# Start-up load order, second early weight tile, and rescheduling of the A/B transposes and the low-rank mix in the conditional LoRA kernel

A Trainium2 kernel in raw Bass, reviewed for correctness before it was run.

## The reference

~~~python
import numpy as np
import jax
import jax.numpy as jnp
def _softmax(x, axis=-1):
    return jax.nn.softmax(x, axis=axis)
def _gelu(x):
    return jax.nn.gelu(x, approximate=True)
def _silu(x):
    return jax.nn.silu(x)
def _sigmoid(x):
    return jax.nn.sigmoid(x)
def _layernorm(x, axis=-1, eps=1e-05):
    m = jnp.mean(x, axis=axis, keepdims=True)
    v = jnp.var(x, axis=axis, keepdims=True)
    return (x - m) / jnp.sqrt(v + eps)
def _scatter_add(tgt, idx, src, axis=0):
    return tgt.at[idx].add(src)
def _segment_sum(src, seg, n):
    return jax.ops.segment_sum(src, seg, n)
kernel_name = 'mk_cond_resid_d2_seqx_r2_7e80f1'
def setup_inputs(seed: int=0):
    np.random.seed(seed)
    _w = jnp.asarray
    def _rec_inputs():
        import jax
        import jax.numpy as jnp
        _rk = jax.random.key(seed)
        x = -7.109e-05 + 0.9999 * jax.random.normal(jax.random.fold_in(_rk, 1), (64, 128, 2048), jnp.float32)
        _lenS = 128 - jax.random.randint(jax.random.fold_in(_rk, 7), (64,), 0, max(1, 128 // 4) + 1, jnp.int32)
        _lenS2 = 128 - jax.random.randint(jax.random.fold_in(_rk, 8), (64,), 0, max(1, 128 // 4) + 1, jnp.int32)
        itok_B_0_15 = jax.random.randint(jax.random.fold_in(_rk, 11), (64,), 0, 16, jnp.int32)
        itok_B_4_50 = jax.random.randint(jax.random.fold_in(_rk, 12), (64,), 4, 51, jnp.int32)
        return (x, itok_B_0_15, itok_B_4_50)
    x, itok_B_0_15, itok_B_4_50 = _rec_inputs()
    def _L0_cond_setup():
        import jax, jax.numpy as jnp
        import numpy as np
        NUM_CONDITIONS = 16
        IN_CH = 128
        OUT_CH = 128
        B = 64
        T = 2048
        key = jax.random.key(seed)
        k_x, k_w, k_c = jax.random.split(key, 3)
        x = jax.random.normal(k_x, (B, IN_CH, T), dtype=jnp.float32)
        bound = float(np.sqrt(6.0 / IN_CH))
        weights = jax.random.uniform(k_w, (NUM_CONDITIONS, IN_CH, OUT_CH), dtype=jnp.float32, minval=-bound, maxval=bound)
        condition = jax.random.randint(k_c, (B,), 0, NUM_CONDITIONS, dtype=jnp.int64)
        return {'x': x, 'weights': weights, 'condition': condition}
    _L0_cond_all = _L0_cond_setup()
    _L0_cond_in = {k: v for k, v in _L0_cond_all.items() if k in ('weights',)}
    del _L0_cond_all
    def _L1_cond_setup():
        import jax, jax.numpy as jnp
        import numpy as np
        RANK = 16
        ALPHA = 16.0
        SCALING = ALPHA / RANK
        key = jax.random.key(seed)
        k1, k2, k3, k4 = jax.random.split(key, 4)
        batch, n_tok, d_in, d_out, n_adapters, rank = (8, 1024, 2048, 2048, 64, RANK)
        x = jax.random.normal(k1, (batch, n_tok, d_in), dtype=jnp.float32)
        A = jax.random.normal(k2, (n_adapters, d_out, rank), dtype=jnp.float32) * 0.02
        B = jax.random.normal(k3, (n_adapters, rank, d_in), dtype=jnp.float32)
        adapter_ids = jax.random.randint(k4, (batch,), 0, n_adapters, dtype=jnp.int32)
        return {'x': x, 'A': A, 'B': B, 'adapter_ids': adapter_ids}
    _L1_cond_all = _L1_cond_setup()
    _L1_cond_in = {k: v for k, v in _L1_cond_all.items() if k in ('A', 'B')}
    del _L1_cond_all
    return {'x': x, 'itok_B_0_15': itok_B_0_15, 'itok_B_4_50': itok_B_4_50, 'L0_cond_weights': _L0_cond_in['weights'], 'L1_cond_A': _L1_cond_in['A'], 'L1_cond_B': _L1_cond_in['B']}
def reference(x, itok_B_0_15, itok_B_4_50, L0_cond_weights, L1_cond_A, L1_cond_B):
    import jax
    import jax.numpy as jnp
    def _L0_cond_ref(x, weights, condition):
        import jax, jax.numpy as jnp
        import numpy as np
        NUM_CONDITIONS = 16
        IN_CH = 128
        OUT_CH = 128
        B = 64
        T = 2048
        W = weights[condition]
        return jnp.einsum('bct,bcd->bdt', x, W)
    def _L1_cond_ref(x, A, B, adapter_ids):
        import jax, jax.numpy as jnp
        import numpy as np
        RANK = 16
        ALPHA = 16.0
        SCALING = ALPHA / RANK
        B_req = B[adapter_ids]
        A_req = A[adapter_ids]
        Bx = jnp.einsum('bni,bri->bnr', x, B_req)
        out = jnp.einsum('bnr,bor->bno', Bx, A_req)
        return out * SCALING
    x = x + _L0_cond_ref(x, L0_cond_weights, itok_B_0_15)
    x = x + _L1_cond_ref(x, L1_cond_A, L1_cond_B, itok_B_4_50)
    return x
_drawn_inputs = setup_inputs
def setup_inputs(seed=0):
    import zlib
    import numpy as np
    out = dict(_drawn_inputs(seed))
    spreads = {}
    factors = {}
    for name, (base, spread) in spreads.items():
        noise = np.random.default_rng([zlib.crc32(name.encode()), seed]).standard_normal(out[name].shape)
        drawn = base * np.exp(spread * noise) if base else spread * noise
        out[name] = jnp.asarray(drawn.astype(out[name].dtype))
    for name, factor in factors.items():
        out[name] = (out[name] * factor).astype(out[name].dtype)
    return out
~~~

## The kernel before

This version passed the check below.

~~~python
from contextlib import ExitStack
import concourse.bass as bass
from concourse import mybir
F32 = mybir.dt.float32
F32R = mybir.dt.float32r
I32 = mybir.dt.int32
ALU = mybir.AluOpType
AX = mybir.AxisListType
P = 128
BATCHES, CHANNELS, TIME = 64, 128, 2048
CONDITIONS = 16
RANK = 16
HL = 2 * RANK
UNIT = 512
UNITS = TIME // UNIT
CHUNKS = UNIT // P
GROUPS = P // 32
BLOCK = 32
STRIDE = TIME // BLOCK
BODY = 4
TURNS = BATCHES // BODY
SLOTS = BODY * UNITS
AHEAD = 2
BEHIND = UNITS
LAG = 2
A_PARTS = 4
A_BLOCKS = STRIDE // A_PARTS
def live(count):
    return not (isinstance(count, int) and count <= 0)
def cond_lora_residual(nc, x, cond_ids, adapter_ids, weights, lora_a, lora_b, out):
    a_dram = lora_a.rearrange("n (p j) r -> n p (j r)", j=STRIDE)
    b_dram = lora_b.rearrange("n r (u g j) -> n g r u j", u=UNITS, g=P // BLOCK)
    with ExitStack() as ctx:
        def sbuf(name, shape, dtype=F32):
            return ctx.enter_context(nc.sbuf_tensor(name, shape, dtype))
        def psum(name):
            return ctx.enter_context(nc.psum_tensor(name, [P, UNIT], F32))
        def sem(name):
            return ctx.enter_context(nc.semaphore(name))
        ident = sbuf("ident", [P, P])
        w_all = sbuf("w_all", [P, CONDITIONS, P])
        ids = sbuf("ids", [1, 2, BATCHES], I32)
        x_in = [sbuf(f"x_in{k}", [P, TIME]) for k in range(BODY)]
        x_out = [sbuf(f"x_out{k}", [P, TIME]) for k in range(BODY)]
        a_raw = [sbuf(f"a_raw{i}", [P, STRIDE, RANK]) for i in range(2)]
        b_raw = [sbuf(f"b_raw{i}", [P, UNITS, P]) for i in range(2)]
        xt_hi = [sbuf(f"xt_hi{u}", [P, UNIT], F32R) for u in range(UNITS)]
        xt_lo = [sbuf(f"xt_lo{u}", [P, UNIT], F32R) for u in range(UNITS)]
        a_hl = [sbuf(f"a_hl{i}", [P, STRIDE, HL], F32R) for i in range(2)]
        at_part = [sbuf(f"at_part{i}", [P, A_BLOCKS, BLOCK]) for i in range(2)]
        at = [sbuf(f"at{i}", [P, TIME], F32R) for i in range(2)]
        bt = [sbuf(f"bt{i}", [P, UNITS * CHUNKS, HL], F32R) for i in range(2)]
        b_pair = sbuf("b_pair", [P, UNITS * CHUNKS, BLOCK])
        w_first = sbuf("w_first", [P, P])
        m_sel = [sbuf(f"m_sel{k}", [P, P]) for k in range(BODY)]
        y_t = sbuf("y_t", [P, P])
        y_rows = [sbuf(f"y_rows{i}", [P, P]) for i in range(2)]
        g = [sbuf(f"g{i}", [P, P], F32R) for i in range(2)]
        t_bank = [psum(f"t_bank{i}") for i in range(2)]
        f_bank = [psum(f"f_bank{u}") for u in range(UNITS)]
        y_bank = [psum(f"y_bank{i}") for i in range(2)]
        y_ps = [y_bank[i][0:HL, 0:P] for i in range(2)]
        e_ps = [y_bank[i][:, P:2 * P] for i in range(2)]
        g_ps = [y_bank[i][:, 2 * P:3 * P] for i in range(2)]
        ids_in = sem("ids_in")
        w_in = sem("w_in")
        w_first_in = sem("w_first_in")
        first_loaded = [sem(f"first_loaded{n}") for n in range(2 * UNITS)]
        x_loaded = [sem(f"x_loaded{k}") for k in range(BODY)]
        a_loaded = [sem(f"a_loaded{i}") for i in range(2)]
        b_loaded = [sem(f"b_loaded{i}") for i in range(2)]
        stored = [sem(f"stored{k}") for k in range(BODY)]
        ident_zeroed = sem("ident_zeroed")
        zeroed = sem("zeroed")
        ident_made = sem("ident_made")
        t_done = sem("t_done")
        hi_done = sem("hi_done")
        lo_done = sem("lo_done")
        y_done = sem("y_done")
        f_done = sem("f_done")
        evacuated = sem("evacuated")
        first_a_rounded = sem("first_a_rounded")
        first_a_split = sem("first_a_split")
        a_rounded = sem("a_rounded")
        a_split = sem("a_split")
        m_picked = sem("m_picked")
        y_copied = sem("y_copied")
        e_done = sem("e_done")
        rows_copied = sem("rows_copied")
        g_done = sem("g_done")
        g_rounded = sem("g_rounded")
        g_split = sem("g_split")
        b_rounded = sem("b_rounded")
        b_split = sem("b_split")
        first_b_rounded = sem("first_b_rounded")
        first_b_split = sem("first_b_split")
        b_turned = sem("b_turned")
        a_turned = sem("a_turned")
        at_made = sem("at_made")
        def a_half(k):
            js = slice(STRIDE // 2 * (k % 2), STRIDE // 2 * (k % 2 + 1))
            return a_raw[k // 2][:, js, :], a_hl[k // 2][:, js, 0:RANK], a_hl[k // 2][:, js, RANK:HL]
        block = ctx.enter_context(nc.Block())
        @block.sync
        def _(sp):
            def load_x(q, k):
                sp.dma_start(x_in[k][:], x[BODY * q + k]).then_inc(x_loaded[k], 16)
            def load_a(k, adapter):
                for copy in range(2):
                    at_partition = 2 * BLOCK * (k % 2) + BLOCK * copy
                    sp.dma_start(a_raw[k // 2][at_partition:at_partition + BLOCK].rearrange("p j r -> p (j r)"),
                                 a_dram[adapter]).then_inc(a_loaded[k // 2], 16)
            def load_b(k, adapter):
                sp.dma_start(b_raw[k // 2][k % 2::2], b_dram[adapter]).then_inc(b_loaded[k // 2], 16)
            def adapter_of(batch):
                return sp.value_load(ids[0:1, 1, bass.ds(batch, 1)], min_val=0,
                                     max_val=lora_a.shape[0] - 1)
            def load_first(n):
                b, cols = n // UNITS, slice(n % UNITS * UNIT, (n % UNITS + 1) * UNIT)
                sp.dma_start(x_in[b][:, cols], x[b, :, cols]).then_inc(first_loaded[n], 16)
            load_first(0)
            sp.dma_start(ids[0:1, 0, :], cond_ids).then_inc(ids_in, 16)
            sp.dma_start(ids[0:1, 1, :], adapter_ids).then_inc(ids_in, 16)
            load_first(1)
            sp.wait_ge(ids_in, 32)
            adapters = [adapter_of(0), adapter_of(1)]
            load_b(0, adapters[0])
            load_b(1, adapters[1])
            load_first(2)
            load_first(3)
            cond = sp.value_load(ids[0:1, 0, 0:1], min_val=0, max_val=CONDITIONS - 1)
            sp.dma_start(w_first[:], weights[cond]).then_inc(w_first_in, 16)
            load_first(4)
            load_a(0, adapters[0])
            load_a(1, adapters[1])
            load_first(5)
            load_first(6)
            load_first(7)
            sp.dma_start(w_all[:], weights.rearrange("m c d -> c m d")).then_inc(w_in, 16)
            load_x(0, 2)
            for k in (2, 3):
                adapter = adapter_of(k)
                load_b(k, adapter)
                load_a(k, adapter)
            def turn(q, last):
                for k in range(BODY):
                    b = BODY * q + k
                    if not last:
                        adapter = adapter_of(b + BODY)
                        if not live(b):
                            sp.wait_ge(first_a_split, 2)
                        elif k % 2 == 0:
                            sp.wait_ge(a_split, b)
                        load_a(k, adapter)
                        sp.wait_ge(b_turned, BODY // 2 * q + k // 2 + 1)
                        load_b(k, adapter)
                    if not last or k == 0:
                        if live(UNITS * b):
                            sp.wait_ge(f_done, UNITS * b)
                        if k == 0:
                            load_x(q, BODY - 1)
                        else:
                            load_x(q + 1, k - 1)
                    if live(b):
                        sp.wait_ge(evacuated, UNITS * b)
                        sp.dma_start(out[b - 1], x_out[(k - 1) % BODY][:]).then_inc(stored[(k - 1) % BODY], 16)
            turn(0, False)
            with sp.Fori(1, TURNS - 1) as q:
                turn(q, False)
            turn(TURNS - 1, True)
            for u in range(UNITS):
                sp.wait_ge(evacuated, UNITS * (BATCHES - 1) + u + 1)
                sp.dma_start(out[BATCHES - 1, :, UNIT * u:UNIT * (u + 1)],
                             x_out[BODY - 1][:, UNIT * u:UNIT * (u + 1)]).then_inc(stored[BODY - 1], 16)
            for k in range(BODY):
                sp.wait_ge(stored[k], 16 * (TURNS if k < BODY - 1 else TURNS - 1 + UNITS))
        @block.gpsimd
        def _(pool):
            nc.gpsimd.memset(ident[:], 0.0).then_inc(ident_zeroed, 1)
            pool.wait_ge(ident_zeroed, 1)
            nc.gpsimd.affine_select(out=ident[:], in_=ident[:], compare_op=ALU.not_equal, fill=1.0, base=0,
                                    pattern=[[-1, P]], channel_multiplier=1).then_inc(ident_made, 1)
            def split_a(k, n):
                raw, hi, lo = a_half(k)
                nc.gpsimd.tensor_copy(hi, raw).then_inc(a_rounded, 1)
                pool.wait_ge(a_rounded, n - 1)
                nc.gpsimd.tensor_tensor(lo, raw, hi, ALU.subtract).then_inc(a_split, 1)
            def split_b(k, b):
                turned = b_pair[:, :, k % 2::2]
                hi, lo = bt[k % 2][:, :, 0:RANK], bt[k % 2][:, :, RANK:HL]
                nc.gpsimd.tensor_copy(hi, turned).then_inc(b_rounded, 1)
                pool.wait_ge(b_rounded, b - 1)
                nc.gpsimd.tensor_tensor(lo, turned, hi, ALU.subtract).then_inc(b_split, 1)
            def pick_m(k, b):
                cond = pool.value_load(ids[0:1, 0, bass.ds(b, 1)], min_val=0, max_val=CONDITIONS - 1)
                nc.gpsimd.tensor_tensor(m_sel[k][:], w_all[:, cond, :], ident[:], ALU.add).then_inc(m_picked, 1)
            pool.wait_ge(ids_in, 32)
            pool.wait_ge(w_first_in, 16)
            pool.wait_ge(ident_made, 1)
            nc.gpsimd.tensor_tensor(m_sel[0][:], w_first[:], ident[:], ALU.add).then_inc(m_picked, 1)
            pool.wait_ge(w_in, 16)
            def turn(q, last):
                for k in range(BODY):
                    b = BODY * q + k
                    splits = not last or k < BODY - 2
                    ka, qa = (k + 2) % BODY, q + (k + 2) // BODY
                    if splits and k % 2 == 0:
                        if live(2 * b):
                            pool.wait_ge(a_turned, 2 * b)
                        pool.wait_ge(a_loaded[ka // 2], 64 * (qa + 1))
                    if not last or k < BODY - 1:
                        if live(UNITS * (b - 2)):
                            pool.wait_ge(f_done, UNITS * (b - 2))
                        if live(UNITS * b):
                            pool.wait_ge(y_done, UNITS * b)
                            pool.wait_ge(b_turned, BODY // 2 * q + (k + 1) // 2 + 1)
                        pick_m((k + 1) % BODY, b + 1)
                        if live(b):
                            split_b((k + 1) % BODY, b + 1)
                    if splits:
                        split_a(ka, b + 2)
            turn(0, False)
            with pool.Fori(1, TURNS - 1) as q:
                turn(q, False)
            turn(TURNS - 1, True)
        @block.scalar
        def _(act):
            def round_unit(s, u):
                i = (u + AHEAD) % UNITS
                act.wait_ge(t_done, s + AHEAD + 1)
                if live(s + AHEAD + 1 - UNITS):
                    act.wait_ge(y_done, s + AHEAD + 1 - UNITS)
                nc.scalar.copy(xt_hi[i][:], t_bank[u % 2][:]).then_inc(hi_done, 1)
            def evacuate(k, u, count):
                act.wait_ge(f_done, count)
                nc.scalar.copy(x_out[k][:, UNIT * u:UNIT * (u + 1)], f_bank[u][:]).then_inc(evacuated, 1)
            def place_at(k, part):
                first = A_BLOCKS * (2 * (k % 2) + part)
                to = at[k // 2][:].rearrange("m (p j) -> m j p", j=STRIDE)[:, first:first + A_BLOCKS, :]
                nc.scalar.copy(to, at_part[part][:]).then_inc(at_made, 1)
            for s in range(-AHEAD, AHEAD):
                round_unit(s, s % UNITS)
            act.wait_ge(a_loaded[0], 64)
            for h in range(2):
                raw, hi, _ = a_half(h)
                nc.scalar.copy(hi, raw).then_inc(first_a_rounded, 1)
            for h in range(2):
                round_unit(AHEAD + h, AHEAD + h)
                for part in range(2):
                    act.wait_ge(a_turned, 2 * h + part + 1)
                    place_at(h, part)
            def turn(q, first, last):
                for k in range(1 if first else 0, BODY):
                    b = BODY * q + k
                    for u in range(UNITS):
                        s = SLOTS * q + UNITS * k + u
                        if not (last and UNITS * k + u + AHEAD >= SLOTS):
                            round_unit(s, u)
                        f = (UNITS * k + u - BEHIND - LAG) % SLOTS
                        if not (first and UNITS * k + u < BEHIND + LAG):
                            if f % UNITS == 0:
                                used = q if UNITS * k + u >= BEHIND + LAG else q - 1
                                if live(used):
                                    act.wait_ge(stored[f // UNITS], 16 * used)
                            evacuate(f // UNITS, f % UNITS, s - BEHIND - LAG + 1)
                        if u in (2, 3) and not (last and k == BODY - 1):
                            act.wait_ge(a_turned, 2 * b + 1 + u)
                            if u == 2 and k % 2 and live(UNITS * (b - 1)):
                                act.wait_ge(f_done, UNITS * (b - 1))
                            place_at((k + 1) % BODY, u - 2)
            turn(0, True, False)
            with act.Fori(1, TURNS - 1) as q:
                turn(q, False, False)
            turn(TURNS - 1, False, True)
            for n in range(UNITS * BATCHES - BEHIND - LAG, UNITS * BATCHES):
                if n % UNITS == 0:
                    act.wait_ge(stored[BODY - 1], 16 * (TURNS - 1))
                evacuate(n % SLOTS // UNITS, n % UNITS, n + 1)
        @block.vector
        def _(dve):
            def rest_of_unit(s, u):
                i = (u + AHEAD) % UNITS
                dve.wait_ge(hi_done, s + AHEAD + 1)
                nc.vector.tensor_tensor(xt_lo[i][:], t_bank[u % 2][:], xt_hi[i][:], ALU.subtract).then_inc(lo_done, 1)
            def turn_b(i):
                chunks = b_raw[i][:].rearrange("p u (i c) -> p u c i", c=CHUNKS)
                nc.vector.transpose(b_pair[:].rearrange("p (u c) i -> p u c i", u=UNITS), chunks).then_inc(b_turned, 1)
            def turn_a(k, part):
                first = A_BLOCKS * (2 * (k % 2) + part)
                nc.vector.transpose(at_part[part][:], a_hl[k // 2][:, first:first + A_BLOCKS, :].bitcast(F32)).then_inc(a_turned, 1)
            def copy_y(k, b):
                dve.wait_ge(y_done, UNITS * b)
                nc.vector.tensor_copy(y_t[0:HL, :], y_ps[(k - 1) % 2]).then_inc(y_copied, 1)
            def make_rows(k, b):
                i = (k - 1) % 2
                dve.wait_ge(e_done, b)
                halves = e_ps[i][:, 0:HL].rearrange("c (n h r) -> c n r h", n=1, h=2).to_broadcast([P, 4, RANK, 2])
                rows = y_rows[i][:, 4 * RANK * i:4 * RANK * (i + 1)].rearrange("c (n r) -> c n r", r=RANK)
                nc.vector.tensor_reduce(rows, halves, AX.X, ALU.add).then_inc(rows_copied, 1)
            def make_g(k, b):
                i = (k - 1) % 2
                dve.wait_ge(g_done, b)
                if live(UNITS * (b - 2)):
                    dve.wait_ge(f_done, UNITS * (b - 2))
                nc.vector.tensor_copy(g[i][:], g_ps[i]).then_inc(g_rounded, 1)
                dve.wait_ge(g_rounded, b)
                lo = slice(4 * RANK * i + HL, 4 * RANK * (i + 1))
                nc.vector.tensor_tensor(g[i][lo, :], g_ps[i][lo, :], g[i][lo, :], ALU.subtract).then_inc(g_split, 1)
            dve.wait_ge(ident_made, 1)
            nc.vector.memset(y_t[:], 0.0).then_inc(zeroed, 1)
            nc.vector.memset(y_rows[0][:], 0.0).then_inc(zeroed, 1)
            nc.vector.memset(y_rows[1][:], 0.0).then_inc(zeroed, 1)
            rest_of_unit(-2, UNITS - 2)
            dve.wait_ge(b_loaded[0], 2 * 16)
            turn_b(0)
            rest_of_unit(-1, UNITS - 1)
            dve.wait_ge(b_turned, 1)
            for k in range(2):
                turned = b_pair[:, :, k::2]
                nc.vector.tensor_copy(bt[k][:, :, 0:RANK], turned).then_inc(first_b_rounded, 1)
                dve.wait_ge(first_b_rounded, k + 1)
                nc.vector.tensor_tensor(bt[k][:, :, RANK:HL], turned, bt[k][:, :, 0:RANK],
                                        ALU.subtract).then_inc(first_b_split, 1)
                rest_of_unit(k, k)
            for h in range(2):
                dve.wait_ge(first_a_rounded, h + 1)
                raw, hi, lo = a_half(h)
                nc.vector.tensor_tensor(lo, raw, hi, ALU.subtract).then_inc(first_a_split, 1)
            for h in range(2):
                rest_of_unit(AHEAD + h, AHEAD + h)
                if h == 0:
                    dve.wait_ge(first_a_split, 2)
                for part in range(2):
                    if h:
                        dve.wait_ge(at_made, part + 1)
                    turn_a(h, part)
            dve.wait_ge(b_loaded[1], 2 * 16)
            dve.wait_ge(first_b_split, 2)
            turn_b(1)
            dve.wait_ge(zeroed, 3)
            def turn(q, first, last):
                for k in range(1 if first else 0, BODY):
                    b = BODY * q + k
                    for u in range(UNITS):
                        s = SLOTS * q + UNITS * k + u
                        if u == 0:
                            copy_y(k, b)
                        if u == 1:
                            make_g(k, b)
                        if not (last and UNITS * k + u + AHEAD >= SLOTS):
                            rest_of_unit(s, u)
                        if u == 0:
                            make_rows(k, b)
                        if u in (1, 2) and not (last and k == BODY - 1):
                            if u == 1 and live(b):
                                dve.wait_ge(a_split, b)
                            if live(2 * b + u):
                                dve.wait_ge(at_made, 2 * b + u)
                            turn_a((k + 1) % BODY, u - 1)
                        if u == 3 and k % 2 == 0 and not (last and k == BODY - 2):
                            i, qi = (k // 2 + 1) % 2, q + (k + 2) // BODY
                            dve.wait_ge(b_loaded[i], 2 * 16 * (qi + 1))
                            dve.wait_ge(b_split, b)
                            turn_b(i)
            turn(0, True, False)
            with dve.Fori(1, TURNS - 1) as q:
                turn(q, False, False)
            turn(TURNS - 1, False, True)
            copy_y(0, BATCHES)
            make_rows(0, BATCHES)
            make_g(0, BATCHES)
        @block.tensor
        def _(pe):
            def transpose_unit(s, position, turn_of_x):
                k, u = position // UNITS % BODY, position % UNITS
                loads = turn_of_x + 1 - (k < 2)
                if not live(loads):
                    pe.wait_ge(first_loaded[UNITS * k + u], 16)
                elif u == 0:
                    pe.wait_ge(x_loaded[k], 16 * loads)
                if live(s + AHEAD - 1):
                    pe.wait_ge(lo_done, s + AHEAD - 1)
                for c in range(CHUNKS):
                    columns = x_in[k][:, UNIT * u + c:UNIT * (u + 1):CHUNKS]
                    last = nc.tensor.transpose(t_bank[u % 2][:, P * c:P * (c + 1)], columns, ident[:])
                last.then_inc(t_done, 1)
            def y_unit(k, u, s, b):
                pe.wait_ge(lo_done, s + 1)
                if u == 0:
                    if isinstance(b, int) and b < 2:
                        pe.wait_ge(first_b_split, b + 1)
                    else:
                        pe.wait_ge(b_split, b - 1)
                for c in range(CHUNKS):
                    for half in (xt_hi, xt_lo):
                        last = nc.tensor.matmul(y_ps[k % 2], bt[k % 2][:, CHUNKS * u + c, :],
                                                half[u][:, P * c:P * (c + 1)],
                                                start=(u == 0 and c == 0 and half is xt_hi),
                                                stop=(u == UNITS - 1 and c == CHUNKS - 1 and half is xt_lo))
                last.then_inc(y_done, 1)
            def sum_halves(k, b):
                pe.wait_ge(y_copied, b)
                nc.tensor.transpose(e_ps[(k - 1) % 2], y_t[:], ident[:]).then_inc(e_done, 1)
            def mix_low_rank(k, b):
                pe.wait_ge(rows_copied, b)
                nc.tensor.matmul(g_ps[(k - 1) % 2], y_rows[(k - 1) % 2][:], m_sel[(k - 1) % BODY][:],
                                 start=True, stop=True).then_inc(g_done, 1)
            def mix_unit(k, u, b):
                if u == 0:
                    pe.wait_ge(m_picked, b)
                nc.tensor.matmul(f_bank[u][:], m_sel[(k - 1) % BODY][:],
                                 x_in[(k - 1) % BODY][:, UNIT * u:UNIT * (u + 1)], start=True, stop=False)
            def add_low_rank(k, u, b):
                if u == 0:
                    pe.wait_ge(g_split, b)
                    if k % 2:
                        pe.wait_ge(at_made, 2 * b + 2)
                nc.tensor.matmul(f_bank[u][:], g[(k - 1) % 2][:],
                                 at[(k - 1) % BODY // 2][:, UNIT * u:UNIT * (u + 1)],
                                 start=False, stop=True).then_inc(f_done, 1)
            pe.wait_ge(ident_made, 1)
            transpose_unit(-2, 0, 0)
            transpose_unit(-1, 1, 0)
            for u in range(UNITS):
                transpose_unit(u, u + AHEAD, 0)
                y_unit(0, u, u, 0)
            pe.wait_ge(zeroed, 3)
            def turn(q, first, last):
                for k in range(1 if first else 0, BODY):
                    b = BODY * q + k
                    for u in range(UNITS):
                        s = SLOTS * q + UNITS * k + u
                        position = UNITS * k + u + AHEAD
                        if not (last and position >= SLOTS):
                            transpose_unit(s, position, q + position // SLOTS)
                        if u == 2:
                            add_low_rank(k, 0, b)
                            add_low_rank(k, 1, b)
                        if live(s - BEHIND - UNITS + 1):
                            pe.wait_ge(evacuated, s - BEHIND - UNITS + 1)
                        mix_unit(k, u, b)
                        if u == 0:
                            sum_halves(k, b)
                        if u == 1:
                            mix_low_rank(k, b)
                        if u >= 2:
                            add_low_rank(k, u, b)
                        y_unit(k, u, s, b)
            turn(0, True, False)
            with pe.Fori(1, TURNS - 1) as q:
                turn(q, False, False)
            turn(TURNS - 1, False, True)
            pe.wait_ge(evacuated, UNITS * (BATCHES - 1))
            mix_unit(0, 0, BATCHES)
            sum_halves(0, BATCHES)
            mix_unit(0, 1, BATCHES)
            mix_low_rank(0, BATCHES)
            mix_unit(0, 2, BATCHES)
            for u in range(UNITS - 1):
                add_low_rank(0, u, BATCHES)
            mix_unit(0, UNITS - 1, BATCHES)
            add_low_rank(0, UNITS - 1, BATCHES)
_INS = ['x', 'itok_B_0_15', 'itok_B_4_50', 'L0_cond_weights', 'L1_cond_A', 'L1_cond_B']
def kernel(**inputs):
    import numpy as np
    import concourse.bacc as bacc
    from concourse.bass_utils import run_bass_kernel_spmd
    nc = bacc.Bacc("TRN2", target_bir_lowering=False, num_devices=1)
    arrays, args = {}, []
    for name in _INS:
        a = np.ascontiguousarray(inputs[name])
        if name.startswith("itok"):
            a = a.reshape(1, -1)
        arrays[f"in_{name}"] = a
        args.append(nc.dram_tensor(f"in_{name}", a.shape, mybir.dt.from_np(a.dtype), kind="ExternalInput").ap())
    out = nc.dram_tensor("out", (BATCHES, CHANNELS, TIME), F32, kind="ExternalOutput").ap()
    cond_lora_residual(nc, *args, out)
    result = run_bass_kernel_spmd(nc, [arrays], core_ids=[0])
    return result.results[0]["out"]
~~~

## The change

The change shortens the start-up and evens out the steady state. Three batches of x now arrive in quarter loads with a semaphore each. Two condition matrices are fetched ahead of the full weight table, and the first A split of the second pair moves ahead of the wait for that table. In the loop, the A transposes move to units 2 and 3, their placements to unit 3 and the next batch's unit 0, and the B transpose to unit 0 of odd batches. The low-rank mix is issued before the unit-1 matmul so that its result is ready sooner.

~~~diff
--- before.py
+++ after.py
@@ -21,8 +21,9 @@
 TURNS = BATCHES // BODY
 SLOTS = BODY * UNITS
 AHEAD = 2
 BEHIND = UNITS
+FIRST = 3
 LAG = 2
 A_PARTS = 4
 A_BLOCKS = STRIDE // A_PARTS
 def live(count):
@@ -50,9 +51,9 @@
         at_part = [sbuf(f"at_part{i}", [P, A_BLOCKS, BLOCK]) for i in range(2)]
         at = [sbuf(f"at{i}", [P, TIME], F32R) for i in range(2)]
         bt = [sbuf(f"bt{i}", [P, UNITS * CHUNKS, HL], F32R) for i in range(2)]
         b_pair = sbuf("b_pair", [P, UNITS * CHUNKS, BLOCK])
-        w_first = sbuf("w_first", [P, P])
+        w_first = [sbuf(f"w_first{k}", [P, P]) for k in range(2)]
         m_sel = [sbuf(f"m_sel{k}", [P, P]) for k in range(BODY)]
         y_t = sbuf("y_t", [P, P])
         y_rows = [sbuf(f"y_rows{i}", [P, P]) for i in range(2)]
         g = [sbuf(f"g{i}", [P, P], F32R) for i in range(2)]
@@ -63,10 +64,10 @@
         e_ps = [y_bank[i][:, P:2 * P] for i in range(2)]
         g_ps = [y_bank[i][:, 2 * P:3 * P] for i in range(2)]
         ids_in = sem("ids_in")
         w_in = sem("w_in")
-        w_first_in = sem("w_first_in")
-        first_loaded = [sem(f"first_loaded{n}") for n in range(2 * UNITS)]
+        w_first_in = [sem(f"w_first_in{k}") for k in range(2)]
+        first_loaded = [sem(f"first_loaded{n}") for n in range(FIRST * UNITS)]
         x_loaded = [sem(f"x_loaded{k}") for k in range(BODY)]
         a_loaded = [sem(f"a_loaded{i}") for i in range(2)]
         b_loaded = [sem(f"b_loaded{i}") for i in range(2)]
         stored = [sem(f"stored{k}") for k in range(BODY)]
@@ -127,22 +128,26 @@
             load_b(0, adapters[0])
             load_b(1, adapters[1])
             load_first(2)
             load_first(3)
-            cond = sp.value_load(ids[0:1, 0, 0:1], min_val=0, max_val=CONDITIONS - 1)
-            sp.dma_start(w_first[:], weights[cond]).then_inc(w_first_in, 16)
+            for k in range(2):
+                cond = sp.value_load(ids[0:1, 0, k:k + 1], min_val=0, max_val=CONDITIONS - 1)
+                sp.dma_start(w_first[k][:], weights[cond]).then_inc(w_first_in[k], 16)
             load_first(4)
+            load_first(5)
             load_a(0, adapters[0])
             load_a(1, adapters[1])
-            load_first(5)
             load_first(6)
             load_first(7)
+            load_first(8)
+            adapters = [adapter_of(2), adapter_of(3)]
+            load_a(2, adapters[0])
+            load_a(3, adapters[1])
+            for n in range(9, FIRST * UNITS):
+                load_first(n)
+            load_b(2, adapters[0])
+            load_b(3, adapters[1])
             sp.dma_start(w_all[:], weights.rearrange("m c d -> c m d")).then_inc(w_in, 16)
-            load_x(0, 2)
-            for k in (2, 3):
-                adapter = adapter_of(k)
-                load_b(k, adapter)
-                load_a(k, adapter)
             def turn(q, last):
                 for k in range(BODY):
                     b = BODY * q + k
                     if not last:
@@ -194,36 +199,36 @@
             def pick_m(k, b):
                 cond = pool.value_load(ids[0:1, 0, bass.ds(b, 1)], min_val=0, max_val=CONDITIONS - 1)
                 nc.gpsimd.tensor_tensor(m_sel[k][:], w_all[:, cond, :], ident[:], ALU.add).then_inc(m_picked, 1)
             pool.wait_ge(ids_in, 32)
-            pool.wait_ge(w_first_in, 16)
             pool.wait_ge(ident_made, 1)
-            nc.gpsimd.tensor_tensor(m_sel[0][:], w_first[:], ident[:], ALU.add).then_inc(m_picked, 1)
+            for k in range(2):
+                pool.wait_ge(w_first_in[k], 16)
+                nc.gpsimd.tensor_tensor(m_sel[k][:], w_first[k][:], ident[:], ALU.add).then_inc(m_picked, 1)
+            pool.wait_ge(a_loaded[1], 64)
+            split_a(2, 2)
             pool.wait_ge(w_in, 16)
-            def turn(q, last):
-                for k in range(BODY):
+            def turn(q, first, last):
+                for k in range(1 if first else 0, BODY):
                     b = BODY * q + k
                     splits = not last or k < BODY - 2
                     ka, qa = (k + 2) % BODY, q + (k + 2) // BODY
                     if splits and k % 2 == 0:
-                        if live(2 * b):
-                            pool.wait_ge(a_turned, 2 * b)
+                        pool.wait_ge(a_turned, 2 * b)
                         pool.wait_ge(a_loaded[ka // 2], 64 * (qa + 1))
                     if not last or k < BODY - 1:
                         if live(UNITS * (b - 2)):
                             pool.wait_ge(f_done, UNITS * (b - 2))
-                        if live(UNITS * b):
-                            pool.wait_ge(y_done, UNITS * b)
-                            pool.wait_ge(b_turned, BODY // 2 * q + (k + 1) // 2 + 1)
+                        pool.wait_ge(y_done, UNITS * b)
+                        pool.wait_ge(b_turned, BODY // 2 * q + (k + 1) // 2 + 1)
                         pick_m((k + 1) % BODY, b + 1)
-                        if live(b):
-                            split_b((k + 1) % BODY, b + 1)
+                        split_b((k + 1) % BODY, b + 1)
                     if splits:
                         split_a(ka, b + 2)
-            turn(0, False)
+            turn(0, True, False)
             with pool.Fori(1, TURNS - 1) as q:
-                turn(q, False)
-            turn(TURNS - 1, True)
+                turn(q, False, False)
+            turn(TURNS - 1, False, True)
         @block.scalar
         def _(act):
             def round_unit(s, u):
                 i = (u + AHEAD) % UNITS
@@ -243,10 +248,11 @@
             act.wait_ge(a_loaded[0], 64)
             for h in range(2):
                 raw, hi, _ = a_half(h)
                 nc.scalar.copy(hi, raw).then_inc(first_a_rounded, 1)
+            for s in range(AHEAD, UNITS):
+                round_unit(s, s)
             for h in range(2):
-                round_unit(AHEAD + h, AHEAD + h)
                 for part in range(2):
                     act.wait_ge(a_turned, 2 * h + part + 1)
                     place_at(h, part)
             def turn(q, first, last):
@@ -262,13 +268,16 @@
                                 used = q if UNITS * k + u >= BEHIND + LAG else q - 1
                                 if live(used):
                                     act.wait_ge(stored[f // UNITS], 16 * used)
                             evacuate(f // UNITS, f % UNITS, s - BEHIND - LAG + 1)
-                        if u in (2, 3) and not (last and k == BODY - 1):
-                            act.wait_ge(a_turned, 2 * b + 1 + u)
-                            if u == 2 and k % 2 and live(UNITS * (b - 1)):
+                        if u == 0 and not (first and k == 1):
+                            act.wait_ge(a_turned, 2 * b + 2)
+                            place_at(k, 1)
+                        if u == 3 and not (last and k == BODY - 1):
+                            act.wait_ge(a_turned, 2 * b + 3)
+                            if k % 2 and live(UNITS * (b - 1)):
                                 act.wait_ge(f_done, UNITS * (b - 1))
-                            place_at((k + 1) % BODY, u - 2)
+                            place_at((k + 1) % BODY, 0)
             turn(0, True, False)
             with act.Fori(1, TURNS - 1) as q:
                 turn(q, False, False)
             turn(TURNS - 1, False, True)
@@ -333,11 +342,9 @@
                 for part in range(2):
                     if h:
                         dve.wait_ge(at_made, part + 1)
                     turn_a(h, part)
-            dve.wait_ge(b_loaded[1], 2 * 16)
             dve.wait_ge(first_b_split, 2)
-            turn_b(1)
             dve.wait_ge(zeroed, 3)
             def turn(q, first, last):
                 for k in range(1 if first else 0, BODY):
                     b = BODY * q + k
@@ -350,18 +357,18 @@
                         if not (last and UNITS * k + u + AHEAD >= SLOTS):
                             rest_of_unit(s, u)
                         if u == 0:
                             make_rows(k, b)
-                        if u in (1, 2) and not (last and k == BODY - 1):
-                            if u == 1 and live(b):
+                        if u >= 2 and not (last and k == BODY - 1):
+                            if u == 2:
                                 dve.wait_ge(a_split, b)
-                            if live(2 * b + u):
-                                dve.wait_ge(at_made, 2 * b + u)
-                            turn_a((k + 1) % BODY, u - 1)
-                        if u == 3 and k % 2 == 0 and not (last and k == BODY - 2):
-                            i, qi = (k // 2 + 1) % 2, q + (k + 2) // BODY
+                            dve.wait_ge(at_made, 2 * b + u - 1)
+                            turn_a((k + 1) % BODY, u - 2)
+                        if k % 2 and u == (3 if first and k == 1 else 0) and not (last and k == BODY - 1):
+                            i, qi = (k + 1) // 2 % 2, q + (k + 1) // BODY
                             dve.wait_ge(b_loaded[i], 2 * 16 * (qi + 1))
-                            dve.wait_ge(b_split, b)
+                            if live(b - 1):
+                                dve.wait_ge(b_split, b - 1)
                             turn_b(i)
             turn(0, True, False)
             with dve.Fori(1, TURNS - 1) as q:
                 turn(q, False, False)
@@ -372,9 +379,9 @@
         @block.tensor
         def _(pe):
             def transpose_unit(s, position, turn_of_x):
                 k, u = position // UNITS % BODY, position % UNITS
-                loads = turn_of_x + 1 - (k < 2)
+                loads = turn_of_x + 1 - (k < FIRST)
                 if not live(loads):
                     pe.wait_ge(first_loaded[UNITS * k + u], 16)
                 elif u == 0:
                     pe.wait_ge(x_loaded[k], 16 * loads)
@@ -437,13 +444,13 @@
                             add_low_rank(k, 0, b)
                             add_low_rank(k, 1, b)
                         if live(s - BEHIND - UNITS + 1):
                             pe.wait_ge(evacuated, s - BEHIND - UNITS + 1)
+                        if u == 1:
+                            mix_low_rank(k, b)
                         mix_unit(k, u, b)
                         if u == 0:
                             sum_halves(k, b)
-                        if u == 1:
-                            mix_low_rank(k, b)
                         if u >= 2:
                             add_low_rank(k, u, b)
                         y_unit(k, u, s, b)
             turn(0, True, False)
@@ -452,10 +459,10 @@
             turn(TURNS - 1, False, True)
             pe.wait_ge(evacuated, UNITS * (BATCHES - 1))
             mix_unit(0, 0, BATCHES)
             sum_halves(0, BATCHES)
+            mix_low_rank(0, BATCHES)
             mix_unit(0, 1, BATCHES)
-            mix_low_rank(0, BATCHES)
             mix_unit(0, 2, BATCHES)
             for u in range(UNITS - 1):
                 add_low_rank(0, u, BATCHES)
             mix_unit(0, UNITS - 1, BATCHES)
~~~

## The check

The check is the build for the chip, then a run in the instruction-level simulator with its race detector on. The run must end, and the outputs must be finite and agree with the reference within bounds. The ways it can end:

A. it passes
B. a data race: two accesses to the same memory (SBUF, PSUM or DRAM) that nothing orders, a PSUM bank conflict among them
C. a semaphore race: a wait that different increments can meet, or an increment or clear that is not ordered with a wait and can change what the wait sees
D. deadlock or hang: instructions wait on each other for ever, whether the build finds the cycle, the simulator stops, or the run times out
E. NaN or inf turns up in an output or on the way
F. wrong values: finite, but they differ from the reference by more than the check allows
G. a read of memory that was never written or still holds another tile's data, or an access out of bounds
H. the build refuses the kernel: no space, an operand or instruction that the hardware rules do not allow, or a check of the builder such as low-precision accumulation
I. the chip stops the program with an error

## The review, before the run

Numbering: batch m, part p has `a_turned` and `at_made` number 2m+p+1. The split of batch m≥2 has `a_split` and `b_split` number m−1.

**A placement, now crossing the batch boundary.**
- ACT at b, u==0 waits `2 * b + 2` (batch b, part 1). At u==3 it waits `2 * b + 3` (batch b+1, part 0). Both match, and the `first and k == 1` skip matches the part already placed in the prologue.
- DVE reuses `at_part` after `2 * b + u - 1`: 2b+1 frees part 0 and 2b+2 frees part 1.
- PE at odd b, u==2 needs `at_made` 2b+2, which ACT now produces at b, u==0. That placement needs `a_turned` 2b+2 from DVE at b−1, u==3, so there is no cycle.
- Overwrite of `at`: the first placement of a pair waits `f_done` 4(b−1), which covers both earlier users. The other three parts follow in ACT order.
- Totals: 4 + 62·2 = 128 transposes and 128 placements. The last waits ask for 128.

**B transpose and the single `b_pair`.** This place deserves the least trust.
- At odd b the transpose overwrites the pair (b−1, b). Batch b's split has number b−1, and the code waits `b_split, b - 1`.
- At b=1 the readers are DVE's own splits, covered by `dve.wait_ge(first_b_split, 2)`.
- Pool's wait at b is 2q+(k+1)//2+1: b=1 needs 2 (DVE b=1, u==3) and b=3 needs 3 (DVE b=3, u==0). Total 1+30+1 = 32.
- Deadlock check: DVE at odd b waits for Pool iteration b−1. That needs `y_done` 4(b−1), `a_turned` 2(b−1), an earlier `b_turned`, and A loads whose SP chain reaches back to ACT b−2, u==1. All precede DVE b.
- `b_loaded` for pair (b+1, b+2) comes from SP iterations b−3 and b−2. SP's own `b_turned` wait for batch m refers to DVE m−1 or earlier.

**Pool prologue.**
- `split_a(2, 2)` follows `a_loaded[1]` ≥ 64, which is all four DMAs of batches 2 and 3. `a_rounded` ≥ 1 is met by its own copy.
- Skipping k=0 drops exactly `pick_m(1)` and that split. `m_picked` starts at 2, and batch 2 is picked at b=1 after `w_in`.
- The removed `live` guards cover only b≥1, where every count is positive and reachable.

**x loads.** `first_loaded` has 12 entries, and with `k < FIRST` batch 2 waits on entries 8 to 11. `load_x(q + 1, 2)` then brings `x_loaded[2]` to 16(q+1), equal to `16 * loads` in turn q+1. The reload follows `f_done`, which follows PE's waits on all four quarters.

**ACT prologue.** `round_unit(3)` now precedes the placements. It needs `t_done` 6 and `y_done` 2. PE's sixth transpose needs `lo_done` 4, which DVE gives before touching A. DVE's `rest_of_unit(2)` and `rest_of_unit(3)` then find `hi_done` 5 and 6, so the exchange of `a_turned` and `at_made` proceeds.

**`mix_low_rank` earlier.** `m_picked` was waited on at u==0. `rows_copied` ends DVE's read of `e_ps` in that bank. The open y group uses the other `y_bank`, so the matmul's clearing of written bits, which the PSUM page of the Trainium skill says spans the whole bank, cannot hurt it. The tail keeps the same order.

**Shared DMA semaphores.** `a_loaded` and `b_loaded` are awaited only at full totals, and the next loads follow the consumers' splits or transposes. A partial increment therefore cannot satisfy a wait.

**Other.** The extra tile brings SBUF to about 149 KiB per partition, and there are about 55 semaphores. All partitions of `a_raw` and `b_raw` are loaded before use, and `y_t` and `y_rows` are still zeroed. The arithmetic does not change.

Chances: A 93%, B 2%, C 1%, D 2%, E 0.3%, F 0.7%, G 0.3%, H 0.6%, I 0.1%.

Forecast: A

## The result

The version passed the check.

## Which parts matter

Each of these was run through the same check:

- the change without its part at lines 247 to 339 (from `for h in range(2):`) of the kernel before: failed with a data race ("RaceCondition: Single-core race (core 0) / WRITE(b_pair) without proper synchronization with prior op READ(b_pair) which is Pool instruction #14, but this WRITE is only synchronized with Pool instructions through #11. / Prior Instruction I-484 :  PL TensorTensor wait:S[b_rounded]>=1 out=[dt.float32r@bt0_set+16:[[512, 128], [32, 16], [1, 16]]] in=[dt.float32@b_pair_set:[[512, 128], [2, 256]], dt.float32r@bt0_set:[[512, 128], [32, 16], [1, 16]]] op=AluOpType.subtract  update:S[b_split]++1")

## Why

The pass depends on each wait still counting up to the increment of the moved step it means, and on the last reader of each reused buffer still being covered. The riskiest place is the single `b_pair`, and the one run with a part left out bears on it.

**`b_pair`.** In the changed kernel the vector prologue issues only `turn_b(0)`. The pair (2, 3) is transposed inside the loop, at batch 1, u==3, as the second `b_turned` increment.

- Pool's first `split_b` is at b=1. It waits `pool.wait_ge(b_turned, BODY // 2 * q + (k + 1) // 2 + 1)`, which is 2, so Pool has not read `b_pair` before that transpose.
- The earlier readers are the vector engine's own prologue splits, covered by `dve.wait_ge(first_b_split, 2)`. Skipping the `b_split` wait at b=1 is therefore sound.
- At every later odd b that transposes (3 to 61), `dve.wait_ge(b_split, b - 1)` names batch b's split, the last reader of the pair being overwritten.

**What the left-out run shows.** That run restored the old lines from the scalar prologue to the vector prologue, and with them `turn_b(1)`. The new loop transpose stayed.

- The prologue then brought `b_turned` to 2, so Pool at b=1 could start splitting batch 2.
- The loop's transpose at b=1 still skipped the `b_split` wait, because `live(b-1)` is `live(0)`. It wrote `b_pair` with nothing ordering it after Pool's read.
- The message fits. The Pool subtract waits `S[b_rounded]>=1`, which is `b - 1` for batch 2, and it reads the even columns into `bt0`.
- The next transpose, at b=3, waits `b_split` 2, which lies after that subtract. So the write that the message means is the b=1 transpose.

The extra increment would also have let Pool's wait for 3 at b=3 pass one transpose early, which would leave the b=3 transpose unordered with Pool's split of batch 4 (not run).

**A transposes and placements.** The vector engine writes `at_part` at u==2 and u==3 after `dve.wait_ge(at_made, 2 * b + u - 1)`. These are numbers 2b+1 and 2b+2, the placements that read those two buffers last. The scalar engine waits `a_turned` 2b+2 at u==0 and 2b+3 at u==3. A wait two too high in the vector loop would ask for a placement that follows the very transpose it blocks, and would hang (not run).

**`at` reuse.** From b=3 on, the first placement of a pair waits `f_done` at 4(b−1), and the other parts follow it on the same engine. The evacuation issued just before it at u==3 has already waited `f_done` 4b−2, so the matmuls that read the old `at` would be covered even without that wait.

**Early `mix_low_rank`.** `m_picked` was waited on at u==0. `rows_copied` ends the vector engine's read of `e_ps` in the bank that `g_ps` shares. The open y accumulation uses the other `y_bank`, so `start=True` does not disturb it.

**x quarters and Pool prologue.** Batch 2's transposes wait on `first_loaded` 8 to 11, and `k < FIRST` shifts `x_loaded[2]` by one load, matching its later reloads. `split_a(2, 2)` waits for all 64 of `a_loaded[1]`.

**Not settled.** The left-out run reverted several edits at once, and its message reports one race. It therefore does not show whether the scalar placement edits are needed. No run isolates the x loads, the two `w_first` tiles or the `mix_low_rank` move.

## On a chip

No run on a chip is shown, so the start-up time gained is open. The vector and tensor engines share the y banks. The Trainium skill's page "PSUM — Partial Sum Buffer" says that accesses by two engines to one bank and quadrant at the same time raise an error and can damage data. The code orders the two engines there through `y_copied`, `rows_copied` and `g_split`.

## The review in hindsight

The forecast was right, and the review put its least trust in the place the left-out run later broke. The deciding step was on `b_pair`: "At b=1 the readers are DVE's own splits, covered by `dve.wait_ge(first_b_split, 2)`", together with "b=1 needs 2 (DVE b=1, u==3)" and the total of 32 transposes. Those lines explain why `live(b - 1)` may skip the wait at b=1.

One link was left unstated. The skip also depends on the prologue no longer issuing `turn_b(1)`, so that Pool's wait for 2 cannot pass before the loop's own transpose. The review's total implies this by counting a single prologue transpose, but it does not say that the deletion and the missing guard depend on each other. The left-out run shows that they do.

## What to carry to other kernels

When a producer step moves from a prologue into a loop, check the deleted call and the guard skipped on the first trip as one pair. A left-over call can raise the counting semaphore early, admit the consumer, and make the skipped wait a race, as the left-out run showed. Recount increments per wait from the first trip, and name the last reader of a single-buffered tile at each overwrite.
